# A change to a kernel

A Trainium2 kernel in raw Bass. Each change is traced through the code before it is run; then its result is given, and at the end why.

## The inputs

From the reference program:

~~~python
kernel_name = 'mk_conv_preact_d1_conv_nchw128_r2_94fca1'
~~~

The reference program's inputs, by name, type and shape:

~~~text
x: float32 [4, 64, 128, 128]
L0_conv_w_qkv: float32 [192, 64]
L0_conv_b_qkv: float32 [192]
L0_conv_w_dw: float32 [192, 1, 3, 3]
L0_conv_b_dw: float32 [192]
L0_conv_temperature: float32 [4, 1, 1]
L0_conv_w_mlp: float32 [64, 64]
L0_conv_b_mlp: float32 [64]
L0_conv_w_proj: float32 [64, 64]
L0_conv_b_proj: float32 [64]
~~~

## The kernel

This version passes the check below. Parts that the changes do not touch are left out, as marked.

~~~python
from contextlib import ExitStack
import numpy as np
import concourse.bass as bass
from concourse import mybir
ALU = mybir.AluOpType
ACT = mybir.ActivationFunctionType
F32 = mybir.dt.float32
AX_X = mybir.AxisListType.X
B, C, H, W = 4, 64, 128, 128
HEADS, WS = 4, 8
HW = WS * WS
QKV = 3 * C
P = 2 * C
PAIRS = B // 2
TAPS = 9
EPS = 1e-5
BAND = 2 * WS
BANDS = H // BAND
CHUNKS = PAIRS * BANDS
COLS = W // WS
HALF = C // 2
NW = 4 * COLS
BATCH = 4
BATCHES = COLS // BATCH
STEPS = CHUNKS * BATCHES
PATCH = WS + 2
NPATCH = PATCH * PATCH
EDGES = 9
K = NPATCH + EDGES
FIXED = NPATCH + 3
TOP = FIXED + 3
PIECE = 12
PIECES = QKV // PIECE
WIDE = 2 * BATCH
STAT_ROWS = 512 // W
STATS = H // STAT_ROWS
SPLIT = 16
GATES = 3
LOOKS = (2, 2, 1, 1)
NEG = -3.0e38
TAP_ROWS = 32
PX = 2
TILES = P // TAP_ROWS
BUILDS = HW // (PX * TILES)
def band_of(n):
    return n if n < BANDS else CHUNKS - 1 - n
def rows_used(n):
    return TOP if band_of(n) == 0 else K if band_of(n) == BANDS - 1 else FIXED
def units():
    order = [("mean", 0), ("var", 0)]
    order += [("dw", 0, v) for v in range(3 * HALF // SPLIT)]
    for i in range(STEPS):
        order += fillers(i)
    return {name: at for at, name in enumerate(order)}
def fillers(i):
    n, a = i // BATCHES + 1, i % BATCHES
    if n == CHUNKS:
        return []
    if a < 2:
        fill = [("mix", n, g) for g in range(8 * a, 8 * a + 8)]
    else:
        fill = [("dw", n, v) for v in range(3 * (a - 2), 3 * (a - 2) + 3)]
    if (n, a) == (BANDS - 1, 0):
        fill += [("mean", 1)]
    if (n, a) == (BANDS - 1, 1):
        fill += [("var", 1)]
    return fill
def gates_in(i):
    return (0, 1) if i == 0 else (i + 1, i + 2) if i % 2 and i + 2 < STEPS else ()
def gelus_in(i):
    a = i % BATCHES
    return (0, 1) if i == 0 else (i, i + 1) if a == 2 else gates_in(i) if a == 3 else ()
def looks_until(i):
    return min(i // BATCHES * sum(LOOKS) + sum(LOOKS[:i % BATCHES]), STATS)
def build(nc, x, taps, hot, edges, weights, out):
    with ExitStack() as ctx:
        def sb(name, shape, dt=F32):
            return ctx.enter_context(nc.sbuf_tensor(name, shape, dt))
        def psum(name, shape):
            return ctx.enter_context(nc.psum_tensor(name, shape, F32))
        def sem(name):
            return ctx.enter_context(nc.semaphore(name))
# ... lines 83 to 85 left out
        staged = sb("staged", [P, 2, BAND, W])
        T = sb("T", [P, BAND + 2, W + 2])
        patches = sb("patches", [P, 2, COLS, NPATCH])
        seen = sb("seen", [P, 2, STAT_ROWS, W])
        scores = sb("scores", [P, WIDE, C])
        probs_t = sb("probs_t", [P, WIDE, C])
        v_t = sb("v_t", [P, BATCH * P])
        gate = sb("gate", [P, GATES, 2, BATCH, HW])
        neg_max = sb("neg_max", [P, WIDE])
        total = sb("total", [P, WIDE])
        inv_total = sb("inv_total", [P, WIDE])
        stats = sb("stats", [P, STATS, 6])
        mean_var = sb("mean_var", [P, 2])
# ... lines 99 to 101 left out
        sizes = (P, P, HW, 2 * P, QKV, C, HW, 1)
        consts = sb("consts", [P, sum(sizes)])
        at = [sum(sizes[:n]) for n in range(len(sizes) + 1)]
        ident, group_mean, mlp, proj, w1, other_head, b_mlp, b_proj = (
            consts[:, at[n]:at[n + 1]] for n in range(len(sizes)))
        tap_w = sb("tap_w", [P, 3, QKV])
        hot_b = patches[:].rearrange("p b w k -> p (b w k)")[:, 0:BUILDS * PX * K].rearrange("p (x k) -> p x k", k=K)
        loaded = qkv[:].rearrange("p a k w c -> p (a k w c)").rearrange("p (r w) -> p r w", w=W)
        first = [loaded[:, n * BAND:(n + 1) * BAND] for n in range(6)] + [staged[:, n] for n in range(2)]
        unit_ps = psum("unit_ps", [P, 4, 512])
        rest_ps = psum("rest_ps", [P, 4, 512])
        banks = [unit_ps, rest_ps]
        work = [unit_ps[:, 0:2], unit_ps[:, 2:4]]
        quarter = [half[:, 2 * m:2 * m + 2] for half in banks for m in range(2)]
        pair_ps = rest_ps[:, 0:2]
        turn_ps, proj_ps = pair_ps[:, 0], pair_ps[:, 1]
        score_ps = rest_ps[:, 2:4]
        gate_ps = score_ps[:, :, BATCH * C:]
        x_in = [sem(f"x_in{n}") for n in range(BANDS)]
        x_last = sem("x_last")
        consts_in = sem("consts_in")
        taps_in = sem("taps_in")
        hot_in = sem("hot_in")
        edges_in = sem("edges_in")
# ... lines 126 to 131 left out
        full = [sem("full0"), sem("full1")]
        free = [sem("free0"), sem("free1")]
# ... lines 134 to 141 left out
        centred = sem("centred")
        deviated = sem("deviated")
        seen_done = sem("seen_done")
        patches_ready = sem("patches_ready")
        gate_done = sem("gate_done")
        scores_done = sem("scores_done")
        v_t_done = sem("v_t_done")
        mix_done = sem("mix_done")
        proj_done = sem("proj_done")
        masked = sem("masked")
        max_ready = sem("max_ready")
        shifted = sem("shifted")
        exp_ready = sem("exp_ready")
        total_ready = sem("total_ready")
        inv_ready = sem("inv_ready")
        probs_ready = sem("probs_ready")
        probs_t_ready = sem("probs_t_ready")
        v_t_ready = sem("v_t_ready")
        gate_biased = sem("gate_biased")
        gate_ready = sem("gate_ready")
        table_loaded = sem("table_loaded")
        mixed_ready = sem("mixed_ready")
        out_ready = sem("out_ready")
        number = units()
        halves = x.rearrange("(j b) c h w -> j (b c) h w", j=PAIRS)
        bands = out.rearrange("(j b) c h w -> j (b c) h w", j=PAIRS)
        def wait_full(engine, unit):
            engine.wait_ge(full[number[unit] % 2], number[unit] // 2 + 1)
        def wait_free(engine, unit):
            engine.wait_ge(free[number[unit] % 2], number[unit] // 2 + 1)
        def buffer(unit):
            return number[unit] % 2
        def band_rows(n):
            top = band_of(n) * BAND - 1
            return max(top, 0), min(top + BAND + 2, H), max(-top, 0)
        def evacuate_first(engine, copy, g):
            engine.wait_ge(first_full[g % 4], g // 4 + 1)
            copy(z[0:NPATCH, :, 4 * g:4 * g + 4].rearrange("p c (b t) -> p c b t", t=2),
                 quarter[g % 4][0:NPATCH, :, 0:2 * QKV].rearrange("p t (b c) -> p c b t", b=2)
                 ).then_inc(first_free[g % 4], 1)
        def evacuate_mix(engine, copy, n, g):
            unit = ("mix", n, g)
            wait_full(engine, unit)
            copy(z[0:NPATCH, :, 4 * g:4 * g + 4].rearrange("p c (b t) -> p c b t", t=2),
                 work[buffer(unit)][0:NPATCH, :, 0:2 * QKV].rearrange("p t (b c) -> p c b t", b=2)
                 ).then_inc(free[buffer(unit)], 1)
        def evacuate_dw(engine, copy, n, v):
            unit = ("dw", n, v)
            if n > 1:
                engine.wait_ge(v_t_done, (n - 1) * BATCHES)
            wait_full(engine, unit)
            kind, at = kind_of(v)
            copy(qkv[:, n % 2, kind, :, at:at + SPLIT],
                 work[buffer(unit)][:].rearrange("p a (c w) -> p w (a c)", w=NW)
                 ).then_inc(free[buffer(unit)], 1)
        def kind_of(v):
            return (2, 0, 1)[v // (HALF // SPLIT)], v % (HALF // SPLIT) * SPLIT
        block = ctx.enter_context(nc.Block())
        @block.sync
        def _(sp):
            def load_t(n):
                sp.wait_ge(patches_ready, n)
                lo, hi, to = band_rows(n)
                sp.dma_start(T[:, to:to + hi - lo, 1:1 + W], halves[n // BANDS, :, lo:hi, :]).then_inc(t_in, 16)
            def prefill(n):
                if n < 2:
                    sp.wait_ge(seen_done, 2 * BANDS)
                else:
                    sp.wait_ge(stored[n % 2], (n // 2) * 16)
                rows = slice(band_of(n) * BAND, (band_of(n) + 1) * BAND)
                sp.dma_start(staged[:, n % 2], halves[n // BANDS, :, rows, :]).then_inc(staged_in[n % 2], 16)
            def load_seen(i):
                for p in range(looks_until(i), looks_until(i + 1)):
                    if p >= 2:
                        sp.wait_ge(seen_done, 2 * BANDS + p - 1)
                    rows = slice(p * STAT_ROWS, (p + 1) * STAT_ROWS)
                    sp.dma_start(seen[:, p % 2], halves[1, :, rows, :]).then_inc(seen_in[p % 2], 16)
            def top_rows(which, p):
                wait_full(sp, ("dw", which * BANDS, 5))
                piece = slice(p * PIECE * NW, (p + 1) * PIECE * NW)
                sp.dma_start(z[FIXED:TOP].rearrange("p c w -> p (c w)")[:, piece],
                             edges[EDGES + 3 * which:EDGES + 3 * which + 3, piece]).then_inc(edges_in, 16)
            def store(n):
                sp.wait_ge(out_ready, (n + 1) * BATCHES)
                rows = slice(band_of(n) * BAND, (band_of(n) + 1) * BAND)
                sp.dma_start(bands[n // BANDS, :, rows, :], staged[:, n % 2]).then_inc(stored[n % 2], 16)
            for n in range(BANDS - 1):
                sp.dma_start(first[n], halves[0, :, n * BAND:(n + 1) * BAND, :]).then_inc(x_in[n], 16)
            sp.dma_start(first[-1][:, 0:BAND // 2], halves[0, :, H - BAND:H - BAND // 2, :]).then_inc(x_in[-1], 16)
            sp.dma_start(first[-1][:, BAND // 2:], halves[0, :, H - BAND // 2:, :]).then_inc(x_last, 16)
            sp.wait_ge(x_last, 16)
            sp.dma_start(z[NPATCH:K].rearrange("p c w -> p (c w)"), edges[0:EDGES]).then_inc(edges_in, 16)
# ... lines 234 to 252 left out
            for a in range(BATCHES):
                sp.wait_ge(out_ready, last * BATCHES + a + 1)
                columns = slice(a * BATCH * WS, (a + 1) * BATCH * WS)
                sp.dma_start(bands[PAIRS - 1, :, 0:BAND, columns],
                             staged[:, last % 2, :, columns]).then_inc(stored[last % 2], 16)
            sp.wait_ge(stored[0], 16 * (CHUNKS // 2))
            sp.wait_ge(stored[1], 16 * (CHUNKS // 2 - 1 + BATCHES))
        @block.gpsimd
        def _(pool):
            nc.gpsimd.memset(zeros[:], 0.0).then_inc(zeroed, 1)
        @block.scalar
        def _(act):
            act.dma_start(tap_w[:], taps).then_inc(taps_in, 16)
            act.dma_start(hot_b, hot).then_inc(hot_in, 16)
            act.dma_start(consts[:], weights).then_inc(consts_in, 16)
            def copy(to, of):
                return nc.scalar.activation(to, of, ACT.Copy)
            def evacuate_build(m):
                act.wait_ge(built, m + 1)
                px = PX * TILES
                copy(dw[0:K, :, m * px:(m + 1) * px].rearrange("p c (r x) -> p c r x", x=PX),
                     banks[m % 2][0:K, :, 0:PX * QKV].rearrange("p r (x c) -> p c r x", x=PX)).then_inc(dw_ready, 1)
            def deviation(pair):
                wait_free(act, ("var", pair))
                nc.scalar.activation(small[:, 3:4], small[:, 2:3], ACT.Sqrt).then_inc(deviated, 1)
            def exponent(i):
                act.wait_ge(shifted, i + 1)
                nc.scalar.activation(scores[:], scores[:], ACT.Exp).then_inc(exp_ready, 1)
            def v_up(i):
                act.wait_ge(v_t_done, i + 1)
                if i:
                    act.wait_ge(mix_done, i)
                nc.scalar.activation(v_t[:], turn_ps, ACT.Copy).then_inc(v_t_ready, 1)
            def gelu(j):
                act.wait_ge(gate_biased, j + 1)
                nc.scalar.activation(gate[:, j % GATES], gate[:, j % GATES], ACT.Gelu).then_inc(gate_ready, 1)
            def exp_table(k):
                if k:
                    act.wait_ge(table_loaded, k)
                nc.scalar.activation(small[:, 7:8], zeros[:, 0:1], ACT.Exp).then_inc(table_loaded, 1)
            for m in range(BUILDS):
                evacuate_build(m)
            act.wait_ge(zeroed, 1)
            nc.scalar.activation(small[:, 6:7], zeros[:, 0:1], ACT.Sqrt)
            act.wait_ge(x_in[0], 16)
            act.wait_ge(x_in[1], 16)
            copy(T[:, 1:, 1:1 + W], loaded[:, 0:BAND + 1]).then_inc(first_copied, 1)
            deviation(0)
            exp_table(0)
# ... lines 302 to 306 left out
            for i in range(STEPS):
                n, a = i // BATCHES + 1, i % BATCHES
                more = n < CHUNKS
                if a < 2:
                    if more:
                        evacuate_mix(act, copy, n, 8 * a)
                        evacuate_mix(act, copy, n, 8 * a + 1)
                    exponent(i)
                    v_up(i)
                    if more:
                        for g in range(8 * a + 2, 8 * a + 6):
                            evacuate_mix(act, copy, n, g)
                if a == 2:
                    v_up(i)
                    exponent(i)
                    if more:
                        evacuate_dw(act, copy, n, 0)
                if a == 3:
                    exponent(i)
                    if more:
                        evacuate_dw(act, copy, n, 3)
                    v_up(i)
                if (n, a) == (BANDS - 1, 2):
                    deviation(1)
                now = gelus_in(i)
                for j in now:
                    gelu(j)
                    if more and a == 3 and j == now[0]:
# ... lines 335 to 346 left out
        def _(dve):
            links = [0]
            def copy(to, of):
                return nc.vector.tensor_copy(to, of)
            def link(ins):
                links[0] += 1
                ins.then_inc(chain, 1)
                dve.wait_ge(chain, links[0])
            def aggregate(pair):
                dve.wait_ge(seen_done, 2 * BANDS + pair * STATS)
                nc.vector.bn_aggr(mean_var[:], stats[:].rearrange("p n k -> p (n k)")).then_inc(aggregated, 1)
            def centre(pair):
                unit = ("mean", pair)
                wait_full(dve, unit)
                mean = norm[:, pair, 0:1]
                nc.vector.tensor_copy(mean, work[buffer(unit)][:, 0, 0:1]).then_inc(free[buffer(unit)], 1)
                wait_free(dve, unit)
                link(nc.vector.tensor_tensor(small[:, 0:1], mean_var[:, 0:1], mean, ALU.subtract))
                nc.vector.scalar_tensor_tensor(small[:, 1:2], small[:, 0:1], small[:, 0:1], mean_var[:, 1:2],
                                               op0=ALU.mult, op1=ALU.add).then_inc(centred, 1)
            def variance(pair):
                unit = ("var", pair)
                wait_full(dve, unit)
                nc.vector.tensor_scalar(small[:, 2:3], work[buffer(unit)][:, 0, 0:1], EPS, None,
                                        ALU.add).then_inc(free[buffer(unit)], 1)
            def normaliser(pair):
                dve.wait_ge(deviated, pair + 1)
                link(nc.vector.reciprocal(small[:, 4:5], small[:, 3:4]))
                link(nc.vector.scalar_tensor_tensor(small[:, 5:6], small[:, 4:5], small[:, 4:5], small[:, 2:3],
                                                    op0=ALU.mult, op1=ALU.mult))
                link(nc.vector.tensor_scalar(small[:, 5:6], small[:, 5:6], -0.5, 1.5, ALU.mult, ALU.add))
                link(nc.vector.tensor_tensor(norm[:, pair, 1:2], small[:, 4:5], small[:, 5:6], ALU.mult))
            def pad(edge, pair):
                size = edge.shape[1] * edge.shape[2]
                over = zeros[:, 0:size] if size <= 2 * (BAND + 2) else zeros[:, 0:1].to_broadcast([P, size])
                over = over.rearrange("p (r c) -> p r c", r=edge.shape[1])
                link(nc.vector.tensor_scalar(edge, over, norm[:, pair, 0:1], None, ALU.add))
            def pads(n):
# ... lines 385 to 399 left out
                if n > 1:
                    wait_full(dve, ("mix", n - 1, COLS - 1))
            def normalise(n, b, at=0, size=COLS):
                pair = n // BANDS
                rows = T[:, b * WS:b * WS + PATCH, at * WS:]
                line = rows.ap[1][0]
                windows = bass.AP(rows.tensor, rows.offset, [rows.ap[0], [WS, size], [line, PATCH], [1, PATCH]])
                last = nc.vector.tensor_scalar(patches[:, b, at:at + size].rearrange("p w (r c) -> p w r c", r=PATCH),
                                               windows, norm[:, pair, 0:1], norm[:, pair, 1:2], ALU.subtract, ALU.mult)
                if b == 1:
                    last.then_inc(patches_ready if at + size == COLS else half_ready, 1)
            def look(p):
                dve.wait_ge(seen_in[p % 2], (p // 2 + 1) * 16)
                nc.vector.bn_stats(stats[:, p], seen[:, p % 2]).then_inc(seen_done, 1)
            def mix(i):
                dve.wait_ge(mix_done, i + 1)
                dve.wait_ge(gate_ready, i + 1)
                held = gate[:, i % GATES].rearrange("p b g y -> p b (g y)")
                nc.vector.tensor_tensor(held, pair_ps[:, :, 0:BATCH * HW], held, ALU.mult).then_inc(mixed_ready, 1)
            def scores_up(i):
                dve.wait_ge(scores_done, i + 1)
                if i:
                    dve.wait_ge(probs_t_ready, i)
                over = [P, 2, BATCH, C]
                nc.vector.tensor_tensor(scores[:].rearrange("p (h g) d -> p h g d", h=2),
                                        score_ps[:, :, 0:BATCH * C].rearrange("p h (g d) -> p h g d", d=C),
                                        other_head.unsqueeze(1).unsqueeze(1).to_broadcast(over),
                                        ALU.add).then_inc(masked, 1)
                dve.wait_ge(masked, i + 1)
                nc.vector.tensor_reduce(neg_max[:], scores[:], AX_X, ALU.max, negate=True).then_inc(max_ready, 1)
                dve.wait_ge(max_ready, i + 1)
                nc.vector.tensor_tensor(scores[:], scores[:], neg_max[:].unsqueeze(2).to_broadcast([P, WIDE, C]),
                                        ALU.add).then_inc(shifted, 1)
            def gate_up(j):
                dve.wait_ge(gate_done, j + 1)
                if j >= GATES:
                    dve.wait_ge(proj_done, j - GATES + 1)
                nc.vector.tensor_tensor(
                    gate[:, j % GATES], gate_ps.rearrange("p b (g y) -> p b g y", y=HW),
                    b_mlp.unsqueeze(1).unsqueeze(1).to_broadcast([P, 2, BATCH, HW]), ALU.add).then_inc(gate_biased, 1)
            def divide(i):
                dve.wait_ge(exp_ready, i + 1)
                nc.vector.tensor_reduce(total[:], scores[:], AX_X, ALU.add).then_inc(total_ready, 1)
                dve.wait_ge(total_ready, i + 1)
                nc.vector.reciprocal(inv_total[:], total[:]).then_inc(inv_ready, 1)
                dve.wait_ge(inv_ready, i + 1)
                nc.vector.tensor_tensor(scores[:], scores[:], inv_total[:].unsqueeze(2).to_broadcast([P, WIDE, C]),
                                        ALU.mult).then_inc(probs_ready, 1)
            def turn(i):
                dve.wait_ge(probs_ready, i + 1)
                if i:
                    dve.wait_ge(mix_done, i)
                nc.vector.transpose(probs_t[:].rearrange("p w d -> p (w d)"),
                                    scores[:].rearrange("p w d -> p (w d)")).then_inc(probs_t_ready, 1)
            def residual(i):
                n, a = i // BATCHES, i % BATCHES
                dve.wait_ge(proj_done, i + 1)
                dve.wait_ge(staged_in[n % 2], (n // 2 + 1) * 16)
                to = staged[:, n % 2, :, a * BATCH * WS:(a + 1) * BATCH * WS]
                nc.vector.scalar_tensor_tensor(to, proj_ps.rearrange("p (r c) -> p r c", r=BAND),
                                               b_proj, to, op0=ALU.add, op1=ALU.add).then_inc(out_ready, 1)
            dve.wait_ge(taps_in, 16)
            wide = tap_w
            nc.vector.tensor_tensor(wide[:, 0], wide[:, 0], wide[:, 1], ALU.mult).then_inc(taps_ready, 1)
            dve.wait_ge(taps_ready, 1)
            nc.vector.tensor_tensor(wide[:, 0], wide[:, 0], wide[:, 2], ALU.mult).then_inc(taps_ready, 1)
            for n in range(BANDS):
                dve.wait_ge(x_in[n], 16)
                for r in range(BAND // STAT_ROWS):
                    if n == BANDS - 1 and r == BAND // STAT_ROWS // 2:
                        dve.wait_ge(x_last, 16)
                    last = nc.vector.bn_stats(stats[:, n * (BAND // STAT_ROWS) + r],
                                              first[n][:, r * STAT_ROWS:(r + 1) * STAT_ROWS])
                last.then_inc(seen_done, 2)
            dve.wait_ge(consts_in, 16)
            aggregate(0)
# ... lines 476 to 489 left out
            for i in range(STEPS):
                n, a = i // BATCHES + 1, i % BATCHES
                if i:
                    mix(i - 1)
                if (n, a) == (BANDS - 1, 1):
                    centre(1)
                if (n, a) == (BANDS - 1, 2):
                    variance(1)
                scores_up(i)
                now = gates_in(i)
                if now:
                    gate_up(now[0])
                elif i:
                    residual(i - 1)
                divide(i)
                turn(i)
                if now:
                    if i:
                        residual(i - 1)
                    gate_up(now[1])
                if n < CHUNKS and a == 2:
                    evacuate_dw(dve, copy, n, 1)
                if (n, a) == (BANDS - 1, 2):
                    normaliser(1)
                if a == 2 and n + 1 < CHUNKS:
                    pads(n + 1)
# ... lines 516 to 525 left out
        def _(pe):
            def take(unit):
                if number[unit] > 1:
                    pe.wait_ge(free[buffer(unit)], number[unit] // 2)
                return work[buffer(unit)]
            def build_dw(m):
                if m > 1:
                    pe.wait_ge(dw_ready, m - 1)
                for x in range(PX):
                    for r in range(TILES):
                        rows = slice(r * TAP_ROWS, (r + 1) * TAP_ROWS)
                        last = nc.tensor.matmul(banks[m % 2][0:K, r, x * QKV:(x + 1) * QKV],
                                                hot_b[rows, m * PX + x, :], tap_w[rows, 0], start=True, stop=True)
                last.then_inc(built, 1)
            def idle_products(count):
                for _ in range(count):
                    nc.tensor.matmul(rest_ps[:, 0, 0:QKV], group_mean, w1, start=True, stop=True)
            def group_mean_of(pair):
                unit = ("mean", pair)
                to = take(unit)
                pe.wait_ge(aggregated, pair + 1)
                nc.tensor.matmul(to[:, 0, 0:1], group_mean, mean_var[:, 0:1], start=True,
                                 stop=True).then_inc(full[buffer(unit)], 1)
            def group_var_of(pair):
                unit = ("var", pair)
                to = take(unit)
                pe.wait_ge(centred, pair + 1)
                nc.tensor.matmul(to[:, 0, 0:1], group_mean, small[:, 1:2], start=True,
                                 stop=True).then_inc(full[buffer(unit)], 1)
            def mix_channels(n, g):
                unit = ("mix", n, g)
                to = take(unit)
                if g == 0:
                    pe.wait_ge(patches_ready, n + 1)
                mix_group(to, g).then_inc(full[buffer(unit)], 1)
            def mix_group(to, g):
                for b in range(2):
                    for t in range(2):
                        image = slice(t * C, (t + 1) * C)
                        last = nc.tensor.matmul(
                            to[0:NPATCH, t, b * QKV:(b + 1) * QKV],
                            patches[image, b, g], w1[image],
                            start=True, stop=True)
                return last
            def mix_first(g):
                if g >= 4:
                    pe.wait_ge(first_free[g % 4], g // 4)
                if g == 0:
                    pe.wait_ge(half_ready, 1)
                    wait_free(pe, ("mean", 0))
                    wait_free(pe, ("var", 0))
                if g == COLS // 2:
                    pe.wait_ge(patches_ready, 1)
                mix_group(quarter[g % 4], g).then_inc(first_full[g % 4], 1)
            def depthwise(n, v):
                unit = ("dw", n, v)
                to = take(unit)
                if v == 0 and n == 0:
                    for m in range(4):
                        pe.wait_ge(first_free[m], COLS // 4)
                if v == 0 and n:
                    wait_free(pe, ("mix", n, COLS - 2))
                    wait_free(pe, ("mix", n, COLS - 1))
                if v == 0:
                    pe.wait_ge(edges_in, 16 * (1 + PIECES * sum(n >= m for m in (BANDS - 1, CHUNKS - 1))))
                used = rows_used(n)
                kind, at = kind_of(v)
                for m in range(SPLIT):
                    for h in range(2):
                        c = kind * C + h * HALF + at + m
                        last = nc.tensor.matmul(to[h * HW:(h + 1) * HW, m // 8, m % 8 * NW:(m % 8 + 1) * NW],
                                                dw[0:used, c, :], z[0:used, c, :], start=True, stop=True)
                last.then_inc(full[buffer(unit)], 1)
            def fill(units):
                for unit in units:
                    if unit[0] == "mix":
                        mix_channels(*unit[1:])
                    elif unit[0] == "dw":
                        depthwise(*unit[1:])
                    elif unit[0] == "mean":
                        group_mean_of(unit[1])
                    else:
                        group_var_of(unit[1])
            def qkv_of(n):
                wait_free(pe, ("dw", n, 4))
                wait_free(pe, ("dw", n, 5))
            def windows(i, g):
                at = 4 * (i % BATCHES * BATCH + g)
                return qkv[:, i // BATCHES % 2, :, at:at + 4].rearrange("p k w c -> p k (w c)")
            def side(b, h):
                return slice((h ^ b) * HW, (h ^ b) * HW + HW)
            def score(i):
                if i:
                    pe.wait_ge(masked, i)
                    pe.wait_ge(gate_biased, max(j for m in range(i) for j in gates_in(m)) + 1)
                for g in range(BATCH):
                    q, k = windows(i, g)[:, 0], windows(i, g)[:, 1]
                    for b in range(2):
                        pair = slice(b * C, (b + 1) * C)
                        for h in range(2):
                            rows = slice(h * HW, (h + 1) * HW)
                            last = nc.tensor.matmul(score_ps[pair, h, g * C:(g + 1) * C], q[rows, pair], k[rows, pair],
                                                    start=True, stop=True)
                last.then_inc(scores_done, 1)
            def gates(j, i):
                pe.wait_ge(masked, i + 1)
                if j:
                    pe.wait_ge(gate_biased, j)
                if j // BATCHES > i // BATCHES:
                    wait_free(pe, ("dw", j // BATCHES, 0))
                    wait_free(pe, ("dw", j // BATCHES, 1))
                for g in range(BATCH):
                    for b in range(2):
                        for h in range(2):
                            rows = slice(h * HW, (h + 1) * HW)
                            last = nc.tensor.matmul(gate_ps[side(b, h), b, g * HW:(g + 1) * HW],
                                                    windows(j, g)[rows, 2, b * C:(b + 1) * C], mlp[rows],
                                                    start=True, stop=True)
                last.then_inc(gate_done, 1)
            def turn_v(i):
                if i:
                    pe.wait_ge(mixed_ready, i)
                for g in range(BATCH):
                    last = nc.tensor.transpose(pair_ps[:, 0, g * P:(g + 1) * P], windows(i, g)[:, 2], ident)
                last.then_inc(v_t_done, 1)
            def apply_probs(i):
                pe.wait_ge(v_t_ready, i + 1)
                pe.wait_ge(probs_t_ready, i + 1)
                if i:
                    pe.wait_ge(out_ready, i)
                for g in range(BATCH):
                    for h in range(2):
                        at = slice((2 * g + h) * HW, (2 * g + h + 1) * HW)
                        for b in range(2):
                            rows = slice(b * C, (b + 1) * C)
                            last = nc.tensor.matmul(pair_ps[side(b, h), b, g * HW:(g + 1) * HW],
                                                    probs_t[rows, h * BATCH + g, :], v_t[rows, at],
                                                    start=True, stop=True)
                last.then_inc(mix_done, 1)
            def project(i):
                pe.wait_ge(mixed_ready, i + 1)
                for b in range(2):
                    last = nc.tensor.matmul(proj_ps[:, b * 4 * HW:(b + 1) * 4 * HW], proj[:, b * P:(b + 1) * P],
                                            gate[:, i % GATES, b].rearrange("p g (r c) -> p r g c", c=WS),
                                            start=True, stop=True)
                last.then_inc(proj_done, 1)
            pe.wait_ge(hot_in, 16)
            pe.wait_ge(taps_ready, 2)
            for m in range(BUILDS):
                build_dw(m)
            pe.wait_ge(dw_ready, BUILDS)
            pe.wait_ge(consts_in, 16)
            idle_products(24)
            group_mean_of(0)
            group_var_of(0)
            idle_products(6)
            for g in range(COLS):
                mix_first(g)
            for v in range(6):
                depthwise(0, v)
            for i in range(STEPS):
                units_now = fillers(i)
                now = gates_in(i)
                cut = (2, 4, 6) if i % BATCHES < 2 else (0, 1, 3) if i % BATCHES == 2 else (1, 2, 3)
                if i % BATCHES == 0:
                    qkv_of(i // BATCHES)
                if i == 0:
                    fill(units_now[:cut[0]])
                score(i)
                if i:
                    fill(units_now[:cut[0]])
                if now:
                    gates(now[0], i)
                if i:
                    project(i - 1)
                turn_v(i)
                fill(units_now[cut[0]:cut[1]])
                if now:
                    gates(now[1], i)
                fill(units_now[cut[1]:cut[2]])
                apply_probs(i)
                fill(units_now[cut[2]:])
            project(STEPS - 1)
_ORDER = ("x", "taps", "hot", "edges", "weights")
def _hot():
    hot = np.zeros((TAP_ROWS, HW, K), np.float32)
    for y in range(WS):
        for x in range(WS):
            at = hot[:, y * WS + x]
            for tap in range(TAPS):
                dy, dx = divmod(tap, 3)
                at[tap, (y + dy) * PATCH + x + dx] = 1
                left, right = x == 0 and dx == 0, x == WS - 1 and dx == 2
                top, bottom = y == 0 and dy == 0, y == WS - 1 and dy == 2
                at[TAPS + tap, NPATCH:] = (1, -left, -right, -top, top and left, top and right,
                                           -bottom, bottom and left, bottom and right)
            at[2 * TAPS, NPATCH] = 1
    return hot.reshape(TAP_ROWS, BUILDS, TILES, PX, K).transpose(2, 0, 1, 3, 4).reshape(P, BUILDS * PX * K)
def _edges():
    w = np.arange(NW)
    g, b = w // 4, w // 2 % 2
    left, right, top, bottom = g == 0, g == COLS - 1, b == 0, b == 1
    top_rows = [top, top & left, top & right]
    rows = [w >= 0, left, right, *top_rows, bottom, bottom & left, bottom & right]
    rows += [w < 0] * 3 + top_rows
    return np.repeat(np.stack(rows)[:, None].astype(np.float32), QKV, 1).reshape(EDGES + 6, QKV * NW)
def _other_head():
    head = np.arange(P) % C // (C // HEADS)
    return np.where(head[:, None] == head[None, :C], 0.0, NEG).astype(np.float32)
def kernel(x, L0_conv_w_qkv, L0_conv_b_qkv, L0_conv_w_dw, L0_conv_b_dw, L0_conv_temperature, L0_conv_w_mlp,
# ... lines 736 to 738 left out
    def everywhere(row):
        return np.broadcast_to(row, (P, row.size))
# ... lines 741 to 750 left out
    proj = np.zeros((2, 2, HALF, 2, 2, C), f)
# ... lines 752 to 770 left out
    for name in _ORDER:
        a = np.ascontiguousarray(arrays[name])
        given[f"in_{name}"] = a
        args.append(nc.dram_tensor(f"in_{name}", a.shape, mybir.dt.from_np(a.dtype), kind="ExternalInput").ap())
    args.append(nc.dram_tensor("out_y", (B, C, H, W), F32, kind="ExternalOutput").ap())
# ... lines 776 to 778 left out
~~~

## The check

Each version is built for the chip and then run in the instruction-level simulator with its race detector on. The run must end, and the outputs must be finite and agree with the reference within bounds. A version can fail by a data race, a semaphore race, a deadlock, NaN or inf, wrong values, a read of memory that it has not written, or a refusal by the build. The simulator fills memory that was never written with NaN and refuses most reads of bytes that still belong to an earlier tile.

## Change 1, to the kernel above

~~~diff
--- before.py
+++ after.py
@@ -50,7 +50,11 @@
     order = [("mean", 0), ("var", 0)]
     order += [("dw", 0, v) for v in range(3 * HALF // SPLIT)]
     for i in range(STEPS):
-        order += fillers(i)
+        fill, turns = fillers(i), turns_in(i)
+        if i == 0:
+            order += fill[:2] + turns + fill[2:]
+        else:
+            order += [*fill[:1], *fill[1:2], *turns, *fill[2:]]
     return {name: at for at, name in enumerate(order)}
 def fillers(i):
     n, a = i // BATCHES + 1, i % BATCHES
@@ -65,11 +69,15 @@
     if (n, a) == (BANDS - 1, 1):
         fill += [("var", 1)]
     return fill
-def gates_in(i):
-    return (0, 1) if i == 0 else (i + 1, i + 2) if i % 2 and i + 2 < STEPS else ()
+def turns_in(i):
+    return [("turn", j) for j in (i + 2, i)] if i % BATCHES < 2 else []
+def gate_beside_scores(i):
+    return [i + 2] if i % 2 and i + 2 < STEPS else []
+def gate_beside_apply(i):
+    return [i + 2] if i % 2 == 0 and i + 2 < STEPS else []
 def gelus_in(i):
     a = i % BATCHES
-    return (0, 1) if i == 0 else (i, i + 1) if a == 2 else gates_in(i) if a == 3 else ()
+    return (0, 1) if i == 0 else (i, i + 1) if a == 2 else (i + 1, i + 2) if a == 3 and i + 2 < STEPS else ()
 def looks_until(i):
     return min(i // BATCHES * sum(LOOKS) + sum(LOOKS[:i % BATCHES]), STATS)
 def build(nc, x, taps, hot, edges, weights, out):
@@ -89,7 +97,7 @@
         seen = sb("seen", [P, 2, STAT_ROWS, W])
         scores = sb("scores", [P, WIDE, C])
         probs_t = sb("probs_t", [P, WIDE, C])
-        v_t = sb("v_t", [P, BATCH * P])
+        v_t = sb("v_t", [P, 2, BATCH * P])
         gate = sb("gate", [P, GATES, 2, BATCH, HW])
         neg_max = sb("neg_max", [P, WIDE])
         total = sb("total", [P, WIDE])
@@ -105,6 +113,8 @@
         ident, group_mean, mlp, proj, w1, other_head, b_mlp, b_proj = (
             consts[:, at[n]:at[n + 1]] for n in range(len(sizes)))
         tap_w = sb("tap_w", [P, 3, QKV])
+        late_v_t = tap_w[:].rearrange("p k c -> p (k c)")[:, 0:BATCH * P]
+        v_ts = [v_t[:, 0], v_t[:, 0], v_t[:, 1], late_v_t]
         hot_b = patches[:].rearrange("p b w k -> p (b w k)")[:, 0:BUILDS * PX * K].rearrange("p (x k) -> p x k", k=K)
         loaded = qkv[:].rearrange("p a k w c -> p (a k w c)").rearrange("p (r w) -> p r w", w=W)
         first = [loaded[:, n * BAND:(n + 1) * BAND] for n in range(6)] + [staged[:, n] for n in range(2)]
@@ -114,9 +124,9 @@
         work = [unit_ps[:, 0:2], unit_ps[:, 2:4]]
         quarter = [half[:, 2 * m:2 * m + 2] for half in banks for m in range(2)]
         pair_ps = rest_ps[:, 0:2]
-        turn_ps, proj_ps = pair_ps[:, 0], pair_ps[:, 1]
+        mix_ps, proj_ps = pair_ps[:, :, 0:BATCH * HW], pair_ps[:, :, BATCH * HW:]
         score_ps = rest_ps[:, 2:4]
-        gate_ps = score_ps[:, :, BATCH * C:]
+        gate_ps = [proj_ps, score_ps[:, :, BATCH * C:]]
         x_in = [sem(f"x_in{n}") for n in range(BANDS)]
         x_last = sem("x_last")
         consts_in = sem("consts_in")
@@ -145,7 +155,7 @@
         patches_ready = sem("patches_ready")
         gate_done = sem("gate_done")
         scores_done = sem("scores_done")
-        v_t_done = sem("v_t_done")
+        half_done = sem("half_done")
         mix_done = sem("mix_done")
         proj_done = sem("proj_done")
         masked = sem("masked")
@@ -156,7 +166,6 @@
         inv_ready = sem("inv_ready")
         probs_ready = sem("probs_ready")
         probs_t_ready = sem("probs_t_ready")
-        v_t_ready = sem("v_t_ready")
         gate_biased = sem("gate_biased")
         gate_ready = sem("gate_ready")
         table_loaded = sem("table_loaded")
@@ -188,12 +197,20 @@
         def evacuate_dw(engine, copy, n, v):
             unit = ("dw", n, v)
             if n > 1:
-                engine.wait_ge(v_t_done, (n - 1) * BATCHES)
+                wait_full(engine, ("turn", (n - 1) * BATCHES - 3))
             wait_full(engine, unit)
             kind, at = kind_of(v)
             copy(qkv[:, n % 2, kind, :, at:at + SPLIT],
                  work[buffer(unit)][:].rearrange("p a (c w) -> p w (a c)", w=NW)
                  ).then_inc(free[buffer(unit)], 1)
+        def v_up(engine, copy, i):
+            unit = ("turn", i)
+            used = i if i % BATCHES == 1 else i - 2 if i % BATCHES == 0 else i - 3
+            if used > 0:
+                engine.wait_ge(mix_done, used)
+            wait_full(engine, unit)
+            copy(v_ts[i % BATCHES].rearrange("p (h x) -> p h x", h=2),
+                 work[buffer(unit)][:, :, 0:BATCH * HW]).then_inc(free[buffer(unit)], 1)
         def kind_of(v):
             return (2, 0, 1)[v // (HALF // SPLIT)], v % (HALF // SPLIT) * SPLIT
         block = ctx.enter_context(nc.Block())
@@ -278,11 +295,6 @@
             def exponent(i):
                 act.wait_ge(shifted, i + 1)
                 nc.scalar.activation(scores[:], scores[:], ACT.Exp).then_inc(exp_ready, 1)
-            def v_up(i):
-                act.wait_ge(v_t_done, i + 1)
-                if i:
-                    act.wait_ge(mix_done, i)
-                nc.scalar.activation(v_t[:], turn_ps, ACT.Copy).then_inc(v_t_ready, 1)
             def gelu(j):
                 act.wait_ge(gate_biased, j + 1)
                 nc.scalar.activation(gate[:, j % GATES], gate[:, j % GATES], ACT.Gelu).then_inc(gate_ready, 1)
@@ -312,12 +324,11 @@
                         evacuate_mix(act, copy, n, 8 * a)
                         evacuate_mix(act, copy, n, 8 * a + 1)
                     exponent(i)
-                    v_up(i)
+                    v_up(act, copy, i)
                     if more:
                         for g in range(8 * a + 2, 8 * a + 6):
                             evacuate_mix(act, copy, n, g)
                 if a == 2:
-                    v_up(i)
                     exponent(i)
                     if more:
                         evacuate_dw(act, copy, n, 0)
@@ -325,7 +336,6 @@
                     exponent(i)
                     if more:
                         evacuate_dw(act, copy, n, 3)
-                    v_up(i)
                 if (n, a) == (BANDS - 1, 2):
                     deviation(1)
                 now = gelus_in(i)
@@ -413,11 +423,15 @@
                 nc.vector.bn_stats(stats[:, p], seen[:, p % 2]).then_inc(seen_done, 1)
             def mix(i):
                 dve.wait_ge(mix_done, i + 1)
+                for j in gate_beside_apply(i):
+                    dve.wait_ge(gate_done, j + 1)
                 dve.wait_ge(gate_ready, i + 1)
                 held = gate[:, i % GATES].rearrange("p b g y -> p b (g y)")
-                nc.vector.tensor_tensor(held, pair_ps[:, :, 0:BATCH * HW], held, ALU.mult).then_inc(mixed_ready, 1)
+                nc.vector.tensor_tensor(held, mix_ps, held, ALU.mult).then_inc(mixed_ready, 1)
             def scores_up(i):
                 dve.wait_ge(scores_done, i + 1)
+                for j in gate_beside_scores(i):
+                    dve.wait_ge(gate_done, j + 1)
                 if i:
                     dve.wait_ge(probs_t_ready, i)
                 over = [P, 2, BATCH, C]
@@ -435,7 +449,7 @@
                 if j >= GATES:
                     dve.wait_ge(proj_done, j - GATES + 1)
                 nc.vector.tensor_tensor(
-                    gate[:, j % GATES], gate_ps.rearrange("p b (g y) -> p b g y", y=HW),
+                    gate[:, j % GATES], gate_ps[j % 2].rearrange("p b (g y) -> p b g y", y=HW),
                     b_mlp.unsqueeze(1).unsqueeze(1).to_broadcast([P, 2, BATCH, HW]), ALU.add).then_inc(gate_biased, 1)
             def divide(i):
                 dve.wait_ge(exp_ready, i + 1)
@@ -455,8 +469,8 @@
                 n, a = i // BATCHES, i % BATCHES
                 dve.wait_ge(proj_done, i + 1)
                 dve.wait_ge(staged_in[n % 2], (n // 2 + 1) * 16)
-                to = staged[:, n % 2, :, a * BATCH * WS:(a + 1) * BATCH * WS]
-                nc.vector.scalar_tensor_tensor(to, proj_ps.rearrange("p (r c) -> p r c", r=BAND),
+                to = staged[:, n % 2, :, a * BATCH * WS:(a + 1) * BATCH * WS].rearrange("p (b r) c -> p b r c", b=2)
+                nc.vector.scalar_tensor_tensor(to, proj_ps.rearrange("p b (r c) -> p b r c", r=WS),
                                                b_proj, to, op0=ALU.add, op1=ALU.add).then_inc(out_ready, 1)
             dve.wait_ge(taps_in, 16)
             wide = tap_w
@@ -495,18 +509,24 @@
                     centre(1)
                 if (n, a) == (BANDS - 1, 2):
                     variance(1)
+                late = gate_beside_apply(i - 1) if i else [0]
+                if a == 1:
+                    for j in late:
+                        gate_up(j)
                 scores_up(i)
-                now = gates_in(i)
-                if now:
-                    gate_up(now[0])
-                elif i:
+                if a != 1:
+                    for j in late:
+                        gate_up(j)
+                if i == 0:
+                    gate_up(1)
+                for unit in turns_in(i)[:1]:
+                    v_up(dve, copy, unit[1])
+                for j in gate_beside_scores(i):
+                    gate_up(j)
+                if i:
                     residual(i - 1)
                 divide(i)
                 turn(i)
-                if now:
-                    if i:
-                        residual(i - 1)
-                    gate_up(now[1])
                 if n < CHUNKS and a == 2:
                     evacuate_dw(dve, copy, n, 1)
                 if (n, a) == (BANDS - 1, 2):
@@ -602,6 +622,8 @@
                         mix_channels(*unit[1:])
                     elif unit[0] == "dw":
                         depthwise(*unit[1:])
+                    elif unit[0] == "turn":
+                        turn_v(unit[1])
                     elif unit[0] == "mean":
                         group_mean_of(unit[1])
                     else:
@@ -617,7 +639,6 @@
             def score(i):
                 if i:
                     pe.wait_ge(masked, i)
-                    pe.wait_ge(gate_biased, max(j for m in range(i) for j in gates_in(m)) + 1)
                 for g in range(BATCH):
                     q, k = windows(i, g)[:, 0], windows(i, g)[:, 1]
                     for b in range(2):
@@ -628,9 +649,11 @@
                                                     start=True, stop=True)
                 last.then_inc(scores_done, 1)
             def gates(j, i):
-                pe.wait_ge(masked, i + 1)
-                if j:
-                    pe.wait_ge(gate_biased, j)
+                if j % 2 and i:
+                    pe.wait_ge(masked, i)
+                    pe.wait_ge(gate_biased, j - 1)
+                elif i:
+                    pe.wait_ge(out_ready, i)
                 if j // BATCHES > i // BATCHES:
                     wait_free(pe, ("dw", j // BATCHES, 0))
                     wait_free(pe, ("dw", j // BATCHES, 1))
@@ -638,37 +661,59 @@
                     for b in range(2):
                         for h in range(2):
                             rows = slice(h * HW, (h + 1) * HW)
-                            last = nc.tensor.matmul(gate_ps[side(b, h), b, g * HW:(g + 1) * HW],
+                            last = nc.tensor.matmul(gate_ps[j % 2][side(b, h), b, g * HW:(g + 1) * HW],
                                                     windows(j, g)[rows, 2, b * C:(b + 1) * C], mlp[rows],
                                                     start=True, stop=True)
                 last.then_inc(gate_done, 1)
             def turn_v(i):
-                if i:
-                    pe.wait_ge(mixed_ready, i)
+                unit = ("turn", i)
+                to = take(unit)
                 for g in range(BATCH):
-                    last = nc.tensor.transpose(pair_ps[:, 0, g * P:(g + 1) * P], windows(i, g)[:, 2], ident)
-                last.then_inc(v_t_done, 1)
+                    for h in range(2):
+                        rows = slice(h * HW, (h + 1) * HW)
+                        last = nc.tensor.transpose(to[:, h, g * HW:(g + 1) * HW], windows(i, g)[rows, 2],
+                                                   ident[rows, rows])
+                last.then_inc(full[buffer(unit)], 1)
             def apply_probs(i):
-                pe.wait_ge(v_t_ready, i + 1)
+                wait_free(pe, ("turn", i))
                 pe.wait_ge(probs_t_ready, i + 1)
                 if i:
                     pe.wait_ge(out_ready, i)
+                else:
+                    pe.wait_ge(gate_biased, 1)
                 for g in range(BATCH):
                     for h in range(2):
-                        at = slice((2 * g + h) * HW, (2 * g + h + 1) * HW)
+                        at = slice((h * BATCH + g) * HW, (h * BATCH + g + 1) * HW)
                         for b in range(2):
                             rows = slice(b * C, (b + 1) * C)
-                            last = nc.tensor.matmul(pair_ps[side(b, h), b, g * HW:(g + 1) * HW],
-                                                    probs_t[rows, h * BATCH + g, :], v_t[rows, at],
+                            last = nc.tensor.matmul(mix_ps[side(b, h), b, g * HW:(g + 1) * HW],
+                                                    probs_t[rows, h * BATCH + g, :], v_ts[i % BATCHES][rows, at],
                                                     start=True, stop=True)
                 last.then_inc(mix_done, 1)
+            def gated(i, rows, b):
+                return gate[rows, i % GATES, b].rearrange("p g (r c) -> p r g c", c=WS)
+            def wait_gated(i):
+                pe.wait_ge(mixed_ready, i + 1)
+                for j in gate_beside_apply(i):
+                    pe.wait_ge(gate_biased, j + 1)
             def project(i):
-                pe.wait_ge(mixed_ready, i + 1)
+                wait_gated(i)
                 for b in range(2):
-                    last = nc.tensor.matmul(proj_ps[:, b * 4 * HW:(b + 1) * 4 * HW], proj[:, b * P:(b + 1) * P],
-                                            gate[:, i % GATES, b].rearrange("p g (r c) -> p r g c", c=WS),
-                                            start=True, stop=True)
+                    for t in range(2):
+                        last = nc.tensor.matmul(proj_ps[t * C:(t + 1) * C, b],
+                                                proj[:, b * P + t * C:b * P + (t + 1) * C], gated(i, slice(0, P), b),
+                                                start=True, stop=True)
                 last.then_inc(proj_done, 1)
+            def project_half(i, second):
+                if second:
+                    pe.wait_ge(half_done, i // 4 * 2 + (i % 4 == 0) + 1)
+                else:
+                    wait_gated(i)
+                for b in range(2):
+                    rows = slice((b ^ second) * HW, (b ^ second) * HW + HW)
+                    last = nc.tensor.matmul(proj_ps[:, b], proj[rows, b * P:(b + 1) * P], gated(i, rows, b),
+                                            start=not second, stop=bool(second))
+                last.then_inc(proj_done if second else half_done, 1)
             pe.wait_ge(hot_in, 16)
             pe.wait_ge(taps_ready, 2)
             for m in range(BUILDS):
@@ -684,27 +729,41 @@
             for v in range(6):
                 depthwise(0, v)
             for i in range(STEPS):
-                units_now = fillers(i)
-                now = gates_in(i)
-                cut = (2, 4, 6) if i % BATCHES < 2 else (0, 1, 3) if i % BATCHES == 2 else (1, 2, 3)
-                if i % BATCHES == 0:
+                a, units_now, turns = i % BATCHES, fillers(i), turns_in(i)
+                if a == 0:
                     qkv_of(i // BATCHES)
                 if i == 0:
-                    fill(units_now[:cut[0]])
+                    fill(units_now[:2])
+                    gates(0, 0)
+                    gates(1, 0)
+                for j in gate_beside_scores(i):
+                    gates(j, i)
                 score(i)
-                if i:
-                    fill(units_now[:cut[0]])
-                if now:
-                    gates(now[0], i)
-                if i:
+                if not units_now:
                     project(i - 1)
-                turn_v(i)
-                fill(units_now[cut[0]:cut[1]])
-                if now:
-                    gates(now[1], i)
-                fill(units_now[cut[1]:cut[2]])
+                    fill(turns)
+                elif a < 2:
+                    if i:
+                        fill(units_now[:1])
+                        project_half(i - 1, 0)
+                        fill(units_now[1:2])
+                    fill(turns[:1])
+                    if i:
+                        project_half(i - 1, 1)
+                    fill(turns[1:])
+                    fill(units_now[2:6])
+                elif a == 2:
+                    project(i - 1)
+                    fill(units_now)
+                else:
+                    fill(units_now[:1])
+                    project(i - 1)
+                    fill(units_now[1:])
                 apply_probs(i)
-                fill(units_now[cut[2]:])
+                for j in gate_beside_apply(i):
+                    gates(j, i)
+                if a < 2:
+                    fill(units_now[6:])
             project(STEPS - 1)
 _ORDER = ("x", "taps", "hot", "edges", "weights")
 def _hot():
~~~

### Trace

1. The diff hunk by hunk.
- `units()` gains `("turn", j)` entries in the numbering.
- `gates_in` is replaced by `turns_in`, `gate_beside_scores` and `gate_beside_apply`. `gelus_in` is adapted.
- `v_t` becomes `[P, 2, 512]`. `late_v_t` aliases `tap_w`, and `v_ts` picks a buffer per `i % 4`.
- `mix_ps` is columns 0 to 255 of rest banks 0 and 1, and `proj_ps` is columns 256 to 511. `gate_ps` is two-way: even j uses `proj_ps`, odd j uses the upper score columns in rest banks 2 and 3.
- `half_done` arrives; `v_t_done` and `v_t_ready` go.
- `evacuate_dw` now waits on a turn unit. `v_up` is shared by scalar and vector.
- `mix`, `scores_up`, `gate_up` and `residual` are changed on vector.
- `score`, `gates`, `turn_v`, `apply_probs` and `project` are changed, `project_half` is new, and the tensor step loop is rewritten.

2. Constants: COLS 16, BATCH 4, BATCHES 4, BANDS 8, CHUNKS 16, STEPS 64.

3. Does the tensor issue order match `units()`? Step 0 numbers mix0, mix1, turn2, turn0, then mix2 onward. The loop does `fill(units_now[:2])`, `fill(turns[:1])`, `fill(turns[1:])`, `fill(units_now[2:6])`, and later `[6:]`. Step 5 (a = 1) numbers mix8, mix9, turn7, turn5, and the loop issues the same. Step 60 has no fillers and numbers turn62, turn60; `fill(turns)` agrees. The numbering is consistent.

4. Is each `v_ts` slot free before it is overwritten? Slot `v_t[:, 0]` serves a = 0 and a = 1. For i = 1, `used` is 1, so apply 0 is done. For i = 4, `used` is 2, so apply 1 is done. For i = 6 and i = 7, `used` is 3 and 4, which cover applies 2 and 3. All fit.
`late_v_t` overwrites `tap_w`, which `build_dw` reads. The write first happens in `v_up(3)` behind `wait_full(engine, unit)` for turn 3. Matmuls complete in program order, so the builds are finished by then.

5. Transpose shapes: the input `windows(i, g)[rows, 2]` is `[64, 128]`, the identity is `ident[rows, rows]`, and the output `to[:, h, g*64:...]` is `[128, 64]`. h = 0 and h = 1 are different row tiles but go to different banks of the unit, so the row-tile warning on PSUM is respected. The copy reads columns 0 to 255 of both banks, all written. The layout h*256 + g*64 matches `at` in `apply_probs`.

6. Step 0 on the tensor queue.
- `gates(0, 0)` writes rest banks 0 and 1, upper half. `gates(1, 0)` writes banks 2 and 3, upper half. Then comes `score(0)`. Vector reads banks 2 and 3 only after `scores_done` reaches 1, and that follows both gates.
- turn2 needs mix0 freed, and scalar does that first. turn0 needs mix1 freed, also by scalar.
- `apply_probs(0)` waits `gate_biased` 1, so the bank 0 and 1 read by `gate_up(0)` is finished. It also waits turn 0 freed and `probs_t_ready` 1.
- Vector runs `scores_up(0)`, `gate_up(0)`, `gate_up(1)`, `v_up(2)`, `divide(0)`, `turn(0)`. Scalar runs `exponent(0)`, `v_up(0)`. None waits on a later tensor step.
- `gates(2, 0)` follows. `mix(0)` waits `gate_done` 3, so vector does not read bank 0 or 1 during that write.
Step 0 can finish, given the partly unseen vector and scalar tails.

7. `score` lost its `gate_biased` wait. Can `score(2)` hit banks 2 and 3 while `gate_up(3)` reads them? `gate_up(3)` sits before `turn(1)` in the vector stream. `apply_probs(1)` waits `probs_t_ready` 2, and `score(2)` is behind it on tensor. The vector queue is strict FIFO and the increment comes from an instruction after `gate_up(3)`, so this read has been passed. `score(1)` follows `gates(3, 1)`, which waits `masked` 1 and `gate_biased` 2.

8. Step 1 on tensor (i = 1, a = 1, fillers present): `gates(3, 1)`, `score(1)`, mix8, then `project_half(0, 0)`. `wait_gated(0)` asks `mixed_ready` 1 and, since `gate_beside_apply(0)` is [2], `gate_biased` 3. Vector supplies these: `mix(0)`, then `gate_up(2)` placed before `scores_up(1)` because a is 1. The half issues two matmuls and does `last.then_inc(proj_done if second else half_done, 1)`, so `half_done` becomes 1. Next come mix9 and turn3. turn3 needs mix8 freed, which scalar does.

9. Then `project_half(0, 1)`. It runs `pe.wait_ge(half_done, i // 4 * 2 + (i % 4 == 0) + 1)` with the argument i = 0: 0 + 1 + 1 = 2. Does `half_done` ever reach 2 before this wait? List the first halves in issue order: loop step 1 gives index 0, step 4 gives index 3, step 5 gives index 4, step 8 gives index 7. Step 0 issues none, because of `if i:`. The real counts after each are 1, 2, 3, 4. The formula gives 2 for index 0, 1 for index 3, 4 for index 4, 3 for index 7. It is one too high where i % 4 is 0 and one too low where i % 4 is 3.

10. Could another engine supply the missing increment? In the printed lines `half_done` is incremented only inside `project_half` with `second` equal to 0, on the tensor queue. `half_ready` in `normalise` is a different semaphore. The next such increment is `project_half(3, 0)` at step 4, behind the blocked wait on the same queue. So tensor waits on itself.

11. Who else stops? Vector passes `scores_up(1)` and `v_up(3)`, then in `gate_up(3)` waits `proj_done` 1, which only the blocked second half would post. Scalar may finish `exponent(1)`, since `shifted` comes earlier on vector. Its `v_up(1)` then waits for turn1, which tensor never issues. Sync's stores wait for `out_ready`, which stays at 0.

12. Remaining places. The low count at index 3 would let the second half start before the first has finished, with different row groups of `gate` into one bank, a conflict risk; that is step 4 and is never reached. The evacuation wait `("turn", (n - 1) * BATCHES - 3)` names the last turn of chunk n - 2 (for n = 2 it is turn 1), so it is right. `residual` views `(b r)` as 2 by 8 rows, matching `proj_ps` per bank b. For `project`, each output is `[64, 256]` per t and b, within a bank. No operand was found that the build must refuse.

13. Weighing: the `half_done` target of 2 against a single prior increment holds on every schedule and comes at loop step 1. No earlier race or illegal operand shows in the printed lines, and the step 4 hazard lies behind the stop. Lines left out of `pads`, `kernel` and the engine tails are not judged. The forecast is that the run stops with tensor waiting on `half_done`.

Verdict before the run: it deadlocks (chance of passing: 2 in 100).

### Result

The version failed with a data race.

~~~text
PsumBankConflict: PSUM bank conflict (core 0): PE WRITE(rest_ps) and the earlier PE WRITE(rest_ps) both use PSUM bank 6, partitions 64-95, and nothing orders them: the earlier instruction is PE instruction #390 and engine PE is only synchronized with PE instructions through #352. PSUM collision: two Tensor Engine matmuls from different row tiles (stationary operands at SBUF partitions 64 and 0, tiling mode 64x64) write the same PSUM bank quadrant (partitions 64-127 and 64-127) without ordering. The PE array runs different row tiles of one tiling mode concurrently; on trn2 this is NRT error 1004 (PSUM_COLLISION) at 4 or more fp32 columns per matmul and silently wrong sums at 1-2 columns.
Prior Instruction I-3943 :  PE Matmult out=[dt.float32@rest_ps_set+132544:[[2048, 64], [1, 64]]] in=[dt.float32@consts_set+57664:[[897, 64], [1, 64]], dt.float32@qkv_set+791424:[[12288, 64], [1, 64]]] start_tensor_calc=True stop_tensor_calc=True tile_size=(64, 64) tile_position=(64, 64) 
Current Instruction I-3948 :  PE Matmult out=[dt.float32@rest_ps_set+132096:[[2048, 64], [1, 64]]] in=[dt.float32@qkv_set+2112:[[12288, 64], [1, 64]], dt.float32@qkv_set+64:[[12288, 64], [1, 64]]] start_tensor_calc=True stop_tensor_calc=True tile_size=(64, 64) tile_position=(0, 64) 
~~~

## Trying a fix

The message sets a prior matmul at stationary partition 64, tile (64, 64), with `mlp` from consts as moving operand, against a current one at partition 0, tile (0, 64), both operands from `qkv`. That is `gates(1, 0)` with b = 0, h = 1, then `score(0)` with b = 1, h = 0: both write bank 6, partitions 64-127. The change moved odd gates ahead of `score` and left only queue order, which does not separate row tiles. `score` has to wait for `gate_done`, since its results share those banks by design. The same slip stands where `apply_probs(i)` is followed by `gates(i + 2, i)` in rest banks 0 and 1; that needs `mix_done`. The `half_done` target, found in step 9, must be 1, 2, 3, 4 for indices 0, 3, 4, 7, so the extra one belongs to remainder 3.

~~~diff
--- before.py
+++ after.py
@@ -638,4 +638,6 @@
                 return slice((h ^ b) * HW, (h ^ b) * HW + HW)
             def score(i):
+                for j in gate_beside_scores(i) if i else [1]:
+                    pe.wait_ge(gate_done, j + 1)
                 if i:
                     pe.wait_ge(masked, i)
@@ -650,4 +652,6 @@
                 last.then_inc(scores_done, 1)
             def gates(j, i):
+                if j and j % 2 == 0:
+                    pe.wait_ge(mix_done, i + 1)
                 if j % 2 and i:
                     pe.wait_ge(masked, i)
@@ -707,5 +711,5 @@
             def project_half(i, second):
                 if second:
-                    pe.wait_ge(half_done, i // 4 * 2 + (i % 4 == 0) + 1)
+                    pe.wait_ge(half_done, i // 4 * 2 + (i % 4 == 3) + 1)
                 else:
                     wait_gated(i)
~~~

Each added wait counts only matmuls already issued on the tensor queue, so it cannot block, and it orders the two row tiles in every shared bank. The corrected `half_done` target equals the number of first halves issued, ending at 29 for index 56. Steps 0 to 7 were followed across tensor, vector and scalar without a cycle. The remaining risk lies in the left-out tails and in a fault that the early stop hid, which weighs less than the evidence for a pass. Chance of passing: 80 in 100.

The patched version passed the check.

The pass confirms that the three edits together leave no unordered pair and no stop that the check finds; it does not prove the `mix_done` or `half_done` edit alone, and the patched version was not run on a chip. The patch cures the fault. It keeps the early gates and the half projections, and gives up the overlap of a gate group's last matmuls with `score`, and of `apply_probs` with the even gates behind it.

## Why change 1 failed

The rule is on the Trainium skill's PSUM page: TensorE writes from different row tiles of one tiling mode may not meet in one bank and quadrant at the same time, and software must order them. In the first kernel `gates` waited `masked` for `i + 1`, and every score after the first waited on `gate_biased`.

The hazard is real on trn2: the page measured error 1004 at 4 or more columns, and these matmuls write 64.

The trace in hindsight. Step 6 went wrong. It recorded that `gates(1, 0)` writes banks 2 and 3 of `rest_ps` before `score(0)`, then asked only when vector reads them. It assumed that issue order suffices between tensor writes, though step 5 had just applied the row-tile rule to the transposes. Setting `gate_ps[j % 2][side(b, h), b, ...]` beside `score_ps[pair, h, ...]` would have shown it. Step 7 missed the same pattern in `gates(3, 1)` before `score(1)`, and step 13's statement that no earlier race shows in the printed lines is false.

Step 6 also passed `gates(2, 0)` directly after `apply_probs(0)`, where row tiles 0 and 64 meet in the upper partitions of each of rest banks 0 and 1 with no wait. The first run did not reach it.

Steps 9 and 10 counted a real second fault: `half_done` 2 is awaited when 1 is reachable. The first run ended before it, in loop step 0. The patched version's `(i % 4 == 3)` makes the target equal to the count at each second half, so it also removes the low target that step 12 named.

To carry over. When a change puts two groups of sub-128-row matmuls in one PSUM bank or removes a wait between them, tabulate the row tile per bank and quadrant for both groups. Where the row tiles differ within one tiling mode, tensor issue order alone does not separate the writes.
